# A change to a kernel

A Trainium2 kernel in raw Bass. Each change is traced through the code before it is run; then its result is given, and at the end why.

## The inputs

From the reference program:

~~~python
kernel_name = 'mk_gnn_resnorm_d1_gnn_r32_f2cac2'
_drawn_inputs = setup_inputs
def setup_inputs(seed: int=0):
    np.random.seed(seed)
    _w = jnp.asarray
    def _rec_inputs():
        import jax
        import jax.numpy as jnp
        _gk = jax.random.key(seed)
        x = -0.000202 + 1 * jax.random.normal(jax.random.fold_in(_gk, 1), (50000, 256), jnp.float32)
        src = jax.random.randint(jax.random.fold_in(_gk, 2), (50000,), 0, 50000, jnp.int32)
        dst = jnp.minimum((50000 * jax.random.uniform(jax.random.fold_in(_gk, 3), (50000,)) ** 2.0).astype(jnp.int32), 49999)
        _o = jnp.argsort(dst, stable=True)
        src = src[_o]
        dst = dst[_o]
        edge_attr_64 = -5.3897e-05 + 0.999841 * jax.random.normal(jax.random.fold_in(_gk, 12), (50000, 64), jnp.float32)
        edge_weight1 = jax.random.uniform(jax.random.fold_in(_gk, 13), (50000, 1), jnp.float32, 0.0, 0.999998)
        return (x, src, dst, edge_attr_64, edge_weight1)
    x, src, dst, edge_attr_64, edge_weight1 = _rec_inputs()
    def _L0_gnn_setup():
        import jax, jax.numpy as jnp
        import numpy as np
        LOG2 = float(np.log(2.0))
        def ssp(x):
            return jax.nn.softplus(x) - LOG2
        N_ATOMS, N_EDGES, N_HF, N_RBF = (25000, 12500, 256, 64)
        key = jax.random.key(seed)
        ks = jax.random.split(key, 16)
        s = 1.0 / np.sqrt(N_HF)
        sr = 1.0 / np.sqrt(N_RBF)
        return {'x': jax.random.normal(ks[0], (N_ATOMS, N_HF), jnp.float32), 'rbf': jax.random.normal(ks[1], (N_EDGES, N_RBF), jnp.float32), 'dist_cut': jax.random.uniform(ks[2], (N_EDGES, 1), jnp.float32), 'idx_i': jax.random.randint(ks[3], (N_EDGES,), 0, N_ATOMS), 'idx_j': jax.random.randint(ks[4], (N_EDGES,), 0, N_ATOMS), 'W_in2f': jax.random.normal(ks[5], (N_HF, N_HF), jnp.float32) * s, 'Wf1': jax.random.normal(ks[6], (N_RBF, N_HF), jnp.float32) * sr, 'bf1': jnp.zeros((N_HF,), jnp.float32), 'Wf2': jax.random.normal(ks[7], (N_HF, N_HF), jnp.float32) * s, 'bf2': jnp.zeros((N_HF,), jnp.float32), 'Wo1': jax.random.normal(ks[8], (N_HF, N_HF), jnp.float32) * s, 'bo1': jnp.zeros((N_HF,), jnp.float32), 'Wo2': jax.random.normal(ks[9], (N_HF, N_HF), jnp.float32) * s, 'bo2': jnp.zeros((N_HF,), jnp.float32)}
    _L0_gnn_all = _L0_gnn_setup()
    _L0_gnn_in = {k: v for k, v in _L0_gnn_all.items() if k in ('W_in2f', 'Wf1', 'bf1', 'Wf2', 'bf2', 'Wo1', 'bo1', 'Wo2', 'bo2')}
    del _L0_gnn_all
    return {'x': x, 'src': src, 'dst': dst, 'edge_attr_64': edge_attr_64, 'edge_weight1': edge_weight1, 'L0_gnn_W_in2f': _L0_gnn_in['W_in2f'], 'L0_gnn_Wf1': _L0_gnn_in['Wf1'], 'L0_gnn_bf1': _L0_gnn_in['bf1'], 'L0_gnn_Wf2': _L0_gnn_in['Wf2'], 'L0_gnn_bf2': _L0_gnn_in['bf2'], 'L0_gnn_Wo1': _L0_gnn_in['Wo1'], 'L0_gnn_bo1': _L0_gnn_in['bo1'], 'L0_gnn_Wo2': _L0_gnn_in['Wo2'], 'L0_gnn_bo2': _L0_gnn_in['bo2']}
def setup_inputs(seed=0):
    import zlib
    import numpy as np
    out = dict(_drawn_inputs(seed))
    spreads = {'L0_gnn_bf1': (0.0, 0.8),
     'L0_gnn_bf2': (0.0, 0.509),
     'L0_gnn_bo1': (0.0, 0.336),
     'L0_gnn_bo2': (0.0, 0.1)}
    factors = {}
    for name, (base, spread) in spreads.items():
        noise = np.random.default_rng([zlib.crc32(name.encode()), seed]).standard_normal(out[name].shape)
        drawn = base * np.exp(spread * noise) if base else spread * noise
        out[name] = jnp.asarray(drawn.astype(out[name].dtype))
    for name, factor in factors.items():
        out[name] = (out[name] * factor).astype(out[name].dtype)
    return out
~~~

## The kernel

This version passes the check below. Parts that the changes do not touch are left out, as marked.

~~~python
from contextlib import ExitStack
import concourse.bass as bass
from concourse import mybir
ALU = mybir.AluOpType
ACT = mybir.ActivationFunctionType
F32 = mybir.dt.float32
F32R = mybir.dt.float32r
I32 = mybir.dt.int32
P = 128
R = 4
RING = 8
EARLY = 22
LOG2 = 0.6931471805599453
EXP_CAP = 40.0
EPS = 1e-5
class Group:
    def __init__(self, number, parity, nth, rows):
        self.n, self.par, self.nth, self.rows = number, parity, nth, rows
        self.p = rows // R
        early = isinstance(number, int) and number < EARLY
        self.slot = number % RING if early else parity
        self.last = number - (RING if early else 2)
def wait(eng, sem, value):
    if isinstance(value, int) and value <= 0:
        return
    eng.wait_ge(sem, value)
def build(nc, t, out):
    N, D = t["x"].shape
    E = t["src"].shape[0]
    A = t["edge_attr_64"].shape[1]
    H = D // P
    ROWS = R * P
    assert D == 2 * P and 2 * A == P and E == N and E % R == 0
    G = -(-E // ROWS)
    TAIL = E - (G - 1) * ROWS
    def group(n):
        return Group(n, n % 2, n // 2 + 1, ROWS if n < G - 1 else TAIL)
    def run(eng, *stages, peel=0, start=0):
        lags = [lag for _, lag in stages]
        first = max(max(lags) + 2, peel, start)
        first += (G - 1 - first) % 2
        rounds = (G - 1 - first) // 2
        def straight(steps):
            for s in steps:
                for stage, lag in stages:
                    if 0 <= s - lag < G:
                        stage(group(s - lag))
        straight(range(start, first))
        with eng.Fori(0, rounds) as i:
            for u in range(2):
                for stage, lag in stages:
                    k = first + u - lag
                    stage(Group(i * 2 + k, k % 2, i + (k // 2 + 1), ROWS))
        straight(range(first + 2 * rounds, G + max(lags)))
    acc = nc.dram_tensor("acc", [N + 2 * P, D], F32, kind="Internal").ap()
    with ExitStack() as ctx:
        def sb(name, shape, dt=F32):
            return ctx.enter_context(nc.sbuf_tensor(name, shape, dt))
        def sem(name):
            return ctx.enter_context(nc.semaphore(name))
        bank = [ctx.enter_context(nc.psum_tensor(f"bank{i}", [P, 512], F32)) for i in range(8)]
        ident = sb("ident", [P, P])
        before = sb("before", [P, 3, P])
        ones = sb("ones", [2, P])
        ones_r = sb("ones_r", [2, P], F32R)
        w_in, wf2, wo1, wo2 = (sb(n, [P, H, D]) for n in ("w_in", "wf2", "wo1", "wo2"))
# ... lines 67 to 80 left out
        rows_f = sb("rows_f", [P, 2, ROWS])
        src_t, wgt_t = (sb(n, [P, R, G]) for n in ("src_t", "wgt_t"))
        spare_i = sb("spare_i", [P, 1], I32)
        spare_f = sb("spare_f", [P, 2])
        to_spare = sb("to_spare", [P, R, G])
        half = sb("half", [P, 1])
        neg_half = sb("neg_half", [P, R])
        CLEAR = 2
        zeros = sb("zeros", [P, 4 * D])
        attr = sb("attr", [P, 2, R, 2, A])
        srcb = sb("srcb", [P, 2, ROWS], I32)
        xg = [[sb(f"xg{u}{r}", [P, D]) for r in range(R)] for u in range(2)]
        dst_ix = [sb(f"dst_ix{u}", [P, R], I32) for u in range(2)]
        src_ix = [[sb(f"src_ix{k}{r}", [P, 1], I32) for r in range(R)] for k in range(RING)]
        x_h, x_l = (sb(n, [P, 2, H, R, P], F32R) for n in ("x_h", "x_l"))
        a_h, a_l = (sb(n, [P, R, P], F32R) for n in ("a_h", "a_l"))
        absz, expz, lnz, ssp = (sb(n, [P, H, 512]) for n in ("absz", "expz", "lnz", "ssp"))
        ssp_h, ssp_l = (sb(n, [P, 2, H, R, P], F32R) for n in ("ssp_h", "ssp_l"))
        same = sb("same", [P, 2, 2, 3, P], F32R)
        junk = sb("junk", [P, 2, 3, P])
        earlier = sb("earlier", [P, 2, R])
        move = sb("move", [P, R])
        h_sb, msg = (sb(n, [P, H, 512]) for n in ("h_sb", "msg"))
        msg_h, msg_l = (sb(n, [P, H, R, P], F32R) for n in ("msg_h", "msg_l"))
        m_h, m_l = (sb(n, [P, R, D], F32R) for n in ("m_h", "m_l"))
# ... lines 106 to 114 left out
        dve_own = sem("dve_own")
# ... lines 116 to 120 left out
        made = sem("made")
        cleared = sem("cleared")
        tab_ps = sem("tab_ps")
        tab_sb = sem("tab_sb")
# ... lines 125 to 130 left out
        added = sem("added")
        dst_in = [sem(f"dst_in{u}") for u in range(2)]
        src_ready = sem("src_ready")
        same_ready = sem("same_ready")
        earlier_ready, move_ready = sem("earlier_ready"), sem("move_ready")
        xt_ps = sem("xt_ps")
        xh_sb, xl_sb = sem("xh_sb"), sem("xl_sb")
        at_ps = sem("at_ps")
# ... lines 139 to 148 left out
        y_ps, y_sb = sem("y_ps"), sem("y_sb")
        pool_step, sp_step = sem("pool_step"), sem("sp_step")
# ... lines 151 to 160 left out
        SCATTERS_FROM = 9
        CAUGHT_UP = EARLY + 7
        assert (CAUGHT_UP - SCATTERS_FROM) * 5 // 2 >= (CAUGHT_UP - 6) * 2 + 1
        block = ctx.enter_context(nc.Block())
        CONSTS = 13
        CLEARS = N // P // CLEAR
        CLEARS_A_STEP = 20
# ... lines 168 to 170 left out
        def col(table, r, g):
            return table[0:g.p, r, bass.ds(g.n, 1)]
        @block.sync
        def _(sp):
# ... lines 175 to 200 left out
            def clear(g):
                if isinstance(g.n, int) and g.n * CLEARS_A_STEP <= CLEARS:
                    for c in range(g.n * CLEARS_A_STEP, min((g.n + 1) * CLEARS_A_STEP, CLEARS)):
                        sp.dma_start(acc[c * CLEAR * P:(c + 1) * CLEAR * P, :].rearrange("(p k) d -> p (k d)", k=CLEAR), zeros[:, 0:CLEAR * D]).then_inc(cleared, 16)
                    if (g.n + 1) * CLEARS_A_STEP > CLEARS:
                        rest = N + 2 * P - CLEARS * CLEAR * P
                        sp.dma_start(acc[CLEARS * CLEAR * P:N + 2 * P, :].rearrange("(p k) d -> p (k d)", k=4), zeros[0:rest // 4, 0:4 * D]).then_inc(cleared, 16)
            sp.wait_ge(zeros_made, 1)
            run(sp, (load_dst, 0), (load_attr, 0), (load_src, 2), (clear, 0), peel=CLEARS // CLEARS_A_STEP + 1)
            sp.wait_ge(added, 16 * R * G)
            def fetch_m(g):
                wait(sp, mt_ps, (g.n - 1) * H)
                sp.sem_inc(sp_step, 1)
                sp.dma_start(m_in[0:g.p, g.par].rearrange("p r d -> p (r d)"), rows_of(acc, g).rearrange("(p r) d -> p (r d)", r=R)).then_inc(m_got[g.par], 16)
            def fetch_x(g):
                wait(sp, res_sb, g.n - 1)
                sp.sem_inc(sp_step, 1)
                sp.dma_start(x_in[0:g.p, g.par].rearrange("p r d -> p (r d)"), rows_of(t["x"], g).rearrange("(p r) d -> p (r d)", r=R)).then_inc(x_got[g.par], 16)
            def store(g):
                wait(sp, norm_sb, g.n + 1)
                sp.sem_inc(sp_step, 1)
                sp.dma_start(rows_of(out, g).rearrange("(p r) d -> p (r d)", r=R), normed[0:g.p, g.par].rearrange("p r d -> p (r d)")).then_inc(stored[g.par], 16)
            run(sp, (fetch_m, 0), (fetch_x, 1), (store, 5))
            for u in range(2):
                sp.wait_ge(stored[u], 16 * len(range(u, G, 2)))
        @block.gpsimd
        def _(pool):
            pool.memset(ident[:], 0.0).then_inc(pool_step, 1)
            pool.memset(before[:], 1.0).then_inc(pool_step, 1)
            pool.memset(neg_half[:], -0.5).then_inc(made, 1)
            pool.memset(half[:], 0.5).then_inc(made, 1)
            pool.memset(ones[:], 1.0).then_inc(made, 1)
            pool.iota(spare_i[:], [[0, 1]], base=N, channel_multiplier=1).then_inc(made, 1)
            pool.wait_ge(pool_step, 2)
            pool.affine_select(out=ident[:], in_=ident[:], compare_op=ALU.not_equal, fill=1.0, base=0,
                               pattern=[[-1, P]], channel_multiplier=1).then_inc(made, 1)
            for k in (0, 2):
                pool.affine_select(out=before[:, k], in_=before[:, k], compare_op=ALU.is_gt, fill=0.0, base=0,
                                   pattern=[[-1, P]], channel_multiplier=1).then_inc(made, 1)
            pool.memset(zeros[:], 0.0).then_inc(zeros_made, 1)
            def gather(r):
                def stage(g):
                    pool.wait_ge(dst_in[g.par], g.nth * 16)
                    wait(pool, xt_ps, (g.n - 1) * 2)
                    pool.sem_inc(pool_step, 1)
                    pool.indirect_dma_start(xg[g.par][r][0:g.p, :], None, t["x"],
                                            bass.IndirectOffsetOnAxis(ap=dst_ix[g.par][0:g.p, r:r + 1], axis=0)).then_inc(xg_in[g.par][r], 16)
                return stage
            def scatter(r):
                def stage(g):
                    if isinstance(g.n, int) and g.n == 0 and r == 0:
                        pool.wait_ge(cleared, 16 * (CLEARS + 1))
                    wait(pool, src_ready, g.n + 1)
                    wait(pool, y_sb, g.n * 2 + r // 2 + 1)
                    if r % 2 == 0:
                        wait(pool, added, (g.n * R + r) * 16)
                    pool.sem_inc(pool_step, 1)
                    pool.indirect_dma_start(acc, bass.IndirectOffsetOnAxis(ap=src_ix[g.slot][r][0:g.p, :], axis=0),
                                            sums[g.slot][0:g.p, r], None, compute_op=ALU.add).then_inc(added, 16)
                return stage
            pairs = 0
# ... lines 262 to 267 left out
                            scatter(pair % 2 * 2 + k)(group(pair // 2))
                    gather(r)(group(s))
                pairs = pairs_now
            run(pool, (scatter(2), 6), (scatter(3), 6), (gather(0), 0), (gather(1), 0), (scatter(0), 5), (scatter(1), 5),
                (gather(2), 0), (gather(3), 0), start=CAUGHT_UP)
            def norm(g):
                pool.wait_ge(veps_sb, g.n + 1)
                pool.tensor_tensor(rstd[0:g.p, g.par], veps[0:g.p, g.par], neg_half[0:g.p], ALU.pow).then_inc(rstd_sb, 1)
                pool.wait_ge(rstd_sb, g.n + 1)
                if not isinstance(g.n, int) or g.n >= 2:
                    pool.wait_ge(stored[g.par], (g.nth - 1) * 16)
                pool.sem_inc(pool_step, 1)
                for r in range(R):
                    last = pool.tensor_scalar(normed[0:g.p, g.par, r], res[0:g.p, g.par, r], neg_mean[0:g.p, g.par, r:r + 1],
                                              rstd[0:g.p, g.par, r:r + 1], ALU.add, ALU.mult)
                last.then_inc(norm_sb, 1)
            run(pool, (norm, 0))
        @block.tensor
        def _(pe):
            pe.wait_ge(made, 7)
            pe.wait_ge(rows_cast, 1)
            for k in range(2):
                if k == 1:
# ... lines 291 to 296 left out
                for k in range(H):
                    last = pe.matmul(bank[3][:, 2 * m:2 * m + 2], wf2[:, k, m * P:(m + 1) * P], bf1_two[:, k], start=k == 0, stop=k == H - 1)
            last.then_inc(bias_ps, 1)
            pe.wait_ge(tab_sb, 2)
            def three(o, stat_h, stat_l, mov_h, mov_l):
                terms = [ab for sh, sl, mh, ml in zip(stat_h, stat_l, mov_h, mov_l) for ab in ((sh, mh), (sh, ml), (sl, mh))]
                for n, (a, b) in enumerate(terms):
# ... lines 304 to 306 left out
                def stage(g):
                    for k in range(2):
                        pe.wait_ge(xg_in[g.par][2 * q + k], g.nth * 16)
                    wait(pe, xl_sb, (g.n - 1) * 2 + q + 1)
                    for h in range(H):
                        for k in range(2):
                            c = (h * 2 + k) * P
                            last = pe.transpose(bank[q][:, c:c + g.p], xg[g.par][2 * q + k][0:g.p, h * P:(h + 1) * P], ident[0:g.p, 0:g.p])
                    last.then_inc(xt_ps, 1)
# ... lines 316 to 334 left out
            def h_of(m):
                def stage(g):
                    if m == 0:
                        pe.wait_ge(xl_sb, g.n * 2 + 2)
                    wait(pe, h_kept, g.n * H + m)
                    transposed(m, bank[4][:].rearrange("f (r e) -> f r e", r=R)[:, :, 0:g.p], w_in_h, w_in_l,
                               [x_h[:, g.par, k, :, 0:g.p] for k in range(H)], [x_l[:, g.par, k, :, 0:g.p] for k in range(H)]).then_inc(h_ps, 1)
                return stage
            def w_of(m):
                def stage(g):
                    if m == 0:
                        pe.wait_ge(sspl_sb, g.n * H + H)
                    wait(pe, msg_sb, g.n * H + m)
                    transposed(m, bank[5][:].rearrange("f (r e) -> f r e", r=R)[:, :, 0:g.p], wf2_h, wf2_l,
                               [ssp_h[:, g.par, k, :, 0:g.p] for k in range(H)], [ssp_l[:, g.par, k, :, 0:g.p] for k in range(H)]).then_inc(w_ps, 1)
                return stage
            def out1(q):
                def stage(g):
                    if q == 0:
                        pe.wait_ge(msgl_sb, g.n * H + H)
                    wait(pe, ml_sb, g.n * R + 2 * q)
                    for k in range(2):
                        last = three(bank[6][0:g.p, k * D:(k + 1) * D],
                                     [msg_h[:, h, 2 * q + k, 0:g.p] for h in range(H)], [msg_l[:, h, 2 * q + k, 0:g.p] for h in range(H)],
                                     [wo1_h[:, h] for h in range(H)], [wo1_l[:, h] for h in range(H)])
                    last.then_inc(m_ps, 1)
                return stage
            def summed(q):
                def stage(g):
                    pe.wait_ge(ml_sb, g.n * R + 2 * q + 2)
                    if q == 0:
                        pe.wait_ge(same_ready, g.n * R + R)
                    wait(pe, y_sb, g.n * 2 + q)
                    for k in range(2):
                        o = bank[7][0:g.p, k * D:(k + 1) * D]
                        terms = [(b, m, r) for b, r in (((0, 2 * q), (1, 2 * q + 1)) if k == 0 else ((2, 2 * q + 1),)) for m in (m_h, m_l)]
                        for n, (b, m, r) in enumerate(terms):
                            last = pe.matmul(o, same[0:g.p, g.par, q, b, 0:g.p], m[0:g.p, r], start=n == 0, stop=n == len(terms) - 1)
                    last.then_inc(y_ps, 1)
                return stage
            pe.wait_ge(const_made, 1)
            run(pe, (w_of(1), 2), (turn_a, 0), (summed(0), 3), (h_of(0), 1), (summed(1), 3), (filter1, 0), (turn_x(0), 0),
                (out1(0), 2), (turn_x(1), 0), (w_of(0), 1), (h_of(1), 1), (out1(1), 2))
            def turn2(g):
                pe.wait_ge(m_got[g.par], g.nth * 16)
                wait(pe, ssp2_sb, (g.n - 1) * H)
# ... lines 381 to 391 left out
                            pe.matmul(o, ssp2[:, g.par, h, 2 * q + k, 0:g.p], wo2[:, h, :], start=h == 0, stop=False)
                        last = pe.matmul(o, ones_r[:, 0:g.p], bo2_hl[:], start=False, stop=True)
                    last.then_inc(o_ps, 1)
            run(pe, (turn2, 0), (out2, 1))
        @block.scalar
        def _(act):
            act.preload_act_table_set("natural_log_exp_and_others")
            def high(out_, in_, done):
                act.activation(out_, in_, ACT.Copy).then_inc(done, 1)
            def x_high(q):
                def stage(g):
                    act.wait_ge(xt_ps, g.n * 2 + q + 1)
                    wait(act, h_ps, (g.n - 1) * H)
                    high(x_h[:, g.par, :, 2 * q:2 * q + 2, 0:g.p], bank[q][:].rearrange("f (h k e) -> f h k e", h=H, k=2)[:, :, :, 0:g.p], xh_sb)
                return stage
# ... lines 407 to 410 left out
            def absolute(h):
                def stage(g):
                    act.wait_ge(z_ps, g.n + 1)
                    act.activation(absz[:, h], bank[2 + h][:], ACT.Abs, bias=bf1[:, h:h + 1]).then_inc(abs_sb, 1)
                return stage
            def expo(h):
                def stage(g):
                    act.wait_ge(abs_sb, g.n * H + h + 1)
                    act.activation(expz[:, h], absz[:, h], ACT.Exp, scale=-1.0).then_inc(exp_sb, 1)
                return stage
            def loga(h):
                def stage(g):
                    act.wait_ge(exp_sb, g.n * H + h + 1)
                    wait(act, ssp_sb, (g.n - 1) * H + h + 1)
                    act.activation(lnz[:, h], expz[:, h], ACT.Ln, bias=half[:], scale=0.5).then_inc(ln_sb, 1)
                return stage
            def ssp_high(h):
                def stage(g):
                    act.wait_ge(ssp_sb, g.n * H + h + 1)
                    wait(act, w_ps, (g.n - 1) * H)
                    high(ssp_h[:, g.par, h], ssp[:, h].rearrange("m (r e) -> m r e", r=R), ssph_sb)
                return stage
            def keep_h(m):
                def stage(g):
                    act.wait_ge(h_ps, g.n * H + m + 1)
                    wait(act, msg_sb, (g.n - 1) * H + m + 1)
                    act.activation(h_sb[:, m], bank[4][:], ACT.Copy).then_inc(h_kept, 1)
                return stage
            def msg_high(m):
                def stage(g):
                    act.wait_ge(msg_sb, g.n * H + m + 1)
                    wait(act, m_ps, g.n * 2)
                    high(msg_h[:, m], msg[:, m].rearrange("f (r e) -> f r e", r=R), msgh_sb)
                return stage
            def m_high(q):
                def stage(g):
                    act.wait_ge(m_ps, g.n * 2 + q + 1)
                    wait(act, y_ps, (g.n - 1) * 2 + q + 1)
                    for k in range(2):
                        r = 2 * q + k
                        act.activation(m_h[0:g.p, r], bank[6][0:g.p, k * D:(k + 1) * D], ACT.Copy, scale=col(wgt_t, r, g)).then_inc(mh_sb, 1)
                return stage
            def keep_y(q):
                def stage(g):
                    act.wait_ge(y_ps, g.n * 2 + q + 1)
                    wait(act, added, (g.last * R + 2 * q + 2) * 16)
                    act.activation(sums[g.slot][0:g.p, 2 * q:2 * q + 2].rearrange("e k d -> e (k d)"), bank[7][0:g.p], ACT.Copy).then_inc(y_sb, 1)
                return stage
            act.wait_ge(const_made, 1)
            run(act, (keep_y(0), 4), (msg_high(1), 3), (ssp_high(0), 2), (ssp_high(1), 2), (keep_h(0), 2), (absolute(0), 1),
                (absolute(1), 1), (expo(0), 1), (m_high(0), 3), (keep_y(1), 4), (expo(1), 1), (x_high(0), 1), (loga(0), 1),
                (loga(1), 1), (x_high(1), 1), (keep_h(1), 2), (m_high(1), 3), (a_high, 0), (msg_high(0), 2), peel=EARLY + 4)
            def softplus2(g):
                for h in range(H):
                    act.wait_ge(cap2, g.n * H + h + 1)
# ... lines 466 to 474 left out
                    last = act.activation(squares[0:g.p, r // 2, r % 2 * D:(r % 2 + 1) * D], res[0:g.p, g.par, r], ACT.Square,
                                          bias=neg_mean[0:g.p, g.par, r:r + 1], accum_out=square[0:g.p, g.par, r:r + 1])
                last.then_inc(square_sb, 1)
            run(act, (softplus2, 0), (deviation, 2))
        @block.vector
        def _(dve):
            dve.memset(rows_i[:], 0).then_inc(dve_own, 1)
            dve.memset(rows_f[:, 1], 0.0).then_inc(dve_own, 1)
            dve.wait_ge(dve_own, 2)
            dve.sem_inc(rows_zero, 1)
            dve.wait_ge(rows_in, 16 * 4)
            dve.tensor_copy(rows_f[:, 0], rows_i[:]).then_inc(rows_cast, 1)
            dve.wait_ge(made, 7)
            dve.tensor_copy(spare_f[:, 0:1], spare_i[:]).then_inc(dve_own, 1)
            dve.tensor_scalar(spare_f[:, 1:2], spare_i[:], float(P), None, ALU.add).then_inc(dve_own, 1)
            for k, table in enumerate((src_t, wgt_t)):
                dve.wait_ge(tab_ps, k + 1)
                dve.tensor_copy(table[:].rearrange("p r g -> p (r g)"), bank[k][:, 0:R * G]).then_inc(dve_own, 1)
            dve.wait_ge(dve_own, 6)
            for k in range(2):
                dve.tensor_scalar(to_spare[:, k::2], src_t[:, k::2], -1.0, spare_f[:, k:k + 1], ALU.mult, ALU.add).then_inc(tab_sb, 1)
            def low(out_, whole, high, done, count=1):
                dve.tensor_tensor(out_, whole, high.bitcast(F32), ALU.subtract).then_inc(done, count)
            dve.wait_ge(const_in, 16 * CONSTS)
            for k in range(2):
                dve.tensor_copy(bf1_two[:, :, k], bf1[:]).then_inc(dve_own, 1)
            dve.wait_ge(dve_own, 8)
            dve.sem_inc(two_made, 1)
            for w, wh in ((w_in, w_in_h), (wf2, wf2_h), (wo1, wo1_h), (wf1, wf1_h), (bo2, bo2_h)):
                dve.tensor_copy(wh[:], w[:]).then_inc(dve_own, 1)
            dve.tensor_copy(wf1_hl[0:A], wf1[0:A]).then_inc(dve_own, 1)
            dve.tensor_copy(ones_r[:], ones[:]).then_inc(dve_own, 1)
            dve.tensor_scalar(neg_bf1[:], bf1[:], -1.0, None, ALU.mult).then_inc(dve_own, 1)
            dve.tensor_scalar(bo1_less[:], bo1[:], LOG2, None, ALU.subtract).then_inc(dve_own, 1)
            dve.wait_ge(dve_own, 17)
            for w, wh, wl in ((w_in, w_in_h, w_in_l), (wf2, wf2_h, wf2_l), (wo1, wo1_h, wo1_l), (bo2, bo2_h, bo2_l)):
                low(wl[:], w[:], wh[:], dve_own)
            low(wf1_hl[A:P], wf1[A:P], wf1_h[A:P], dve_own)
            dve.wait_ge(bias_ps, 1)
            dve.tensor_tensor(bias_w[:], bf2[:], bank[3][:, 0:2 * H:2], ALU.add).then_inc(dve_own, 1)
            dve.wait_ge(dve_own, 23)
            dve.tensor_scalar(bo2[:], bo2_l[:].bitcast(F32), ident[0:2, 1:2], None, ALU.mult).then_inc(dve_own, 1)
            dve.wait_ge(dve_own, 24)
            dve.scalar_tensor_tensor(out=bo2_hl[:], in0=bo2_h[:].bitcast(F32), scalar=ident[0:2, 0:1], in1=bo2[:],
                                     op0=ALU.mult, op1=ALU.add).then_inc(const_made, 1)
            def x_low(q):
                def stage(g):
                    dve.wait_ge(xh_sb, g.n * 2 + q + 1)
                    wait(dve, h_ps, (g.n - 1) * H)
                    low(x_l[:, g.par, :, 2 * q:2 * q + 2, 0:g.p], bank[q][:].rearrange("f (h k e) -> f h k e", h=H, k=2)[:, :, :, 0:g.p],
                        x_h[:, g.par, :, 2 * q:2 * q + 2, 0:g.p], xl_sb)
                return stage
# ... lines 527 to 530 left out
            def compare(g):
                dve.wait_ge(srcb_in[g.par], g.nth * 16)
                wait(dve, y_ps, (g.n - 1) * 2)
                sources = srcb[0:g.p, g.par, 0:R * g.p].rearrange("x (e r) -> x r e", r=R)
                blocks = ((0, slice(0, 1)), (1, slice(1, 3)))
                for q in range(2):
                    for k, b in blocks:
                        dve.tensor_scalar(same[0:g.p, g.par, q, b, 0:g.p], sources[:, 2 * q:2 * q + 1 + k], col(src_t, 2 * q + k, g), None,
                                          ALU.is_equal).then_inc(same_ready, 1)
                dve.wait_ge(same_ready, g.n * R + R)
                for q in range(2):
                    for k, b in blocks:
                        dve.tensor_tensor_reduce(out=junk[0:g.p, q, b, 0:g.p], in0=same[0:g.p, g.par, q, b, 0:g.p].bitcast(F32),
                                                 in1=before[0:g.p, b, 0:g.p], scale=1.0, scalar=0.0, op0=ALU.mult, op1=ALU.add,
                                                 accum_out=earlier[0:g.p, g.par, 2 * q + k:2 * q + k + 1]).then_inc(earlier_ready, 1)
            def target(g):
                dve.wait_ge(earlier_ready, g.n * R + R)
                dve.scalar_tensor_tensor(out=move[0:g.p], in0=earlier[0:g.p, g.par], scalar=0.0,
                                         in1=to_spare[0:g.p, :, bass.ds(g.n, 1)].squeeze(2), op0=ALU.is_gt, op1=ALU.mult).then_inc(move_ready, 1)
                dve.wait_ge(move_ready, g.n + 1)
                wait(dve, added, (g.last + 1) * R * 16)
                for r in range(R):
                    last = dve.tensor_tensor(src_ix[g.slot][r][0:g.p], move[0:g.p, r:r + 1], col(src_t, r, g), ALU.add)
                last.then_inc(src_ready, 1)
            def message(m):
                def stage(g):
                    dve.wait_ge(h_kept, g.n * H + m + 1)
                    dve.wait_ge(w_ps, g.n * H + m + 1)
                    wait(dve, msgl_sb, (g.n - 1) * H + m + 1)
                    dve.scalar_tensor_tensor(out=msg[:, m], in0=bank[5][:], scalar=bias_w[:, m:m + 1], in1=h_sb[:, m],
                                             op0=ALU.add, op1=ALU.mult).then_inc(msg_sb, 1)
                return stage
            def msg_low(m):
                def stage(g):
                    dve.wait_ge(msgh_sb, g.n * H + m + 1)
                    wait(dve, m_ps, g.n * 2)
                    low(msg_l[:, m], msg[:, m].rearrange("f (r e) -> f r e", r=R), msg_h[:, m], msgl_sb)
                return stage
            def m_low(q):
                def stage(g):
                    wait(dve, y_ps, (g.n - 1) * 2 + q + 1)
                    dve.wait_ge(mh_sb, g.n * R + 2 * q + 2)
                    for k in range(2):
                        r = 2 * q + k
                        dve.scalar_tensor_tensor(out=m_l[0:g.p, r], in0=bank[6][0:g.p, k * D:(k + 1) * D], scalar=col(wgt_t, r, g),
                                                 in1=m_h[0:g.p, r].bitcast(F32), op0=ALU.mult, op1=ALU.subtract).then_inc(ml_sb, 1)
                return stage
            def softplus(h):
                def stage(g):
                    dve.wait_ge(ln_sb, g.n * H + h + 1)
                    wait(dve, sspl_sb, (g.n - 1) * H + h + 1)
                    dve.scalar_tensor_tensor(out=ssp[:, h], in0=bank[2 + h][:], scalar=neg_bf1[:, h:h + 1], in1=lnz[:, h],
                                             op0=ALU.max, op1=ALU.add).then_inc(ssp_sb, 1)
                return stage
            def ssp_low(h):
                def stage(g):
                    dve.wait_ge(ssph_sb, g.n * H + h + 1)
                    wait(dve, w_ps, (g.n - 1) * H)
                    low(ssp_l[:, g.par, h], ssp[:, h].rearrange("m (r e) -> m r e", r=R), ssp_h[:, g.par, h], sspl_sb)
                return stage
            run(dve, (m_low(0), 3), (message(0), 2), (x_low(0), 1), (softplus(0), 1), (softplus(1), 1), (x_low(1), 1),
                (m_low(1), 3), (message(1), 2), (a_low, 0), (msg_low(0), 2), (target, 3), (msg_low(1), 2), (ssp_low(0), 1),
                (ssp_low(1), 1), (compare, 2), peel=EARLY + 3)
            def cap_2(g):
                for h in range(H):
                    dve.wait_ge(mt_ps, g.n * H + h + 1)
# ... lines 597 to 604 left out
            def residual(g):
# ... lines 606 to 614 left out
                dve.wait_ge(res_sb, g.n + 1)
                dve.tensor_scalar(neg_mean[0:g.p, g.par], total[0:g.p, g.par], -1.0 / D, None, ALU.mult).then_inc(mean_sb, 1)
            def variance(g):
                dve.wait_ge(square_sb, g.n + 1)
                dve.tensor_scalar(veps[0:g.p, g.par], square[0:g.p, g.par], 1.0 / D, EPS, ALU.mult, ALU.add).then_inc(veps_sb, 1)
            run(dve, (cap_2, 0), (variance, 3), (residual, 2), (softplus_2, 0))
_OUT = (50000, 256)
def kernel(**inputs):
    import numpy as np
# ... lines 624 to 627 left out
    for name, value in inputs.items():
        a = np.ascontiguousarray(value)
        arrays[f"in_{name}"] = a
        t[name] = nc.dram_tensor(f"in_{name}", a.shape, mybir.dt.from_np(a.dtype), kind="ExternalInput").ap()
    out = nc.dram_tensor("out_0", _OUT, F32, kind="ExternalOutput").ap()
# ... lines 633 to 635 left out
~~~

## The check

Each version is built for the chip and then run in the instruction-level simulator with its race detector on. The run must end, and the outputs must be finite and agree with the reference within bounds. A version can fail by a data race, a semaphore race, a deadlock, NaN or inf, wrong values, a read of memory that it has not written, or a refusal by the build. The simulator fills memory that was never written with NaN and refuses most reads of bytes that still belong to an earlier tile. The race detector takes semaphore waits and drains, with what follows from them, as order. Queue order serves between TensorE's matmuls and transposes, except in the row-tile case below; on another engine it does not order a compute instruction's write after an earlier compute instruction's read, whatever the distance. It also counts as data races, when nothing orders them, two engines on one PSUM bank and 32-partition quadrant, reads included; two matmuls from different row tiles of one tiling mode into one bank and quadrant; and two Pool instructions in which different Q7 cores both read or both write the same 16 partitions, the cores being counted from each operand's start partition. A wait on an engine's compute instruction covers its earlier compute instructions. Most reads of SBUF or PSUM bytes last written under another tensor's name are refused, padding included.

## Change 1, to the kernel above

~~~diff
--- before.py
+++ after.py
@@ -52,7 +52,7 @@
                     k = first + u - lag
                     stage(Group(i * 2 + k, k % 2, i + (k // 2 + 1), ROWS))
         straight(range(first + 2 * rounds, G + max(lags)))
-    acc = nc.dram_tensor("acc", [N + 2 * P, D], F32, kind="Internal").ap()
+    acc = nc.dram_tensor("acc", [N + R * P, D], F32, kind="Internal").ap()
     with ExitStack() as ctx:
         def sb(name, shape, dt=F32):
             return ctx.enter_context(nc.sbuf_tensor(name, shape, dt))
@@ -60,7 +60,7 @@
             return ctx.enter_context(nc.semaphore(name))
         bank = [ctx.enter_context(nc.psum_tensor(f"bank{i}", [P, 512], F32)) for i in range(8)]
         ident = sb("ident", [P, P])
-        before = sb("before", [P, 3, P])
+        later = sb("later", [P, R, P])
         ones = sb("ones", [2, P])
         ones_r = sb("ones_r", [2, P], F32R)
         w_in, wf2, wo1, wo2 = (sb(n, [P, H, D]) for n in ("w_in", "wf2", "wo1", "wo2"))
@@ -81,7 +81,7 @@
         rows_f = sb("rows_f", [P, 2, ROWS])
         src_t, wgt_t = (sb(n, [P, R, G]) for n in ("src_t", "wgt_t"))
         spare_i = sb("spare_i", [P, 1], I32)
-        spare_f = sb("spare_f", [P, 2])
+        spare_f = sb("spare_f", [P, R])
         to_spare = sb("to_spare", [P, R, G])
         half = sb("half", [P, 1])
         neg_half = sb("neg_half", [P, R])
@@ -91,14 +91,14 @@
         srcb = sb("srcb", [P, 2, ROWS], I32)
         xg = [[sb(f"xg{u}{r}", [P, D]) for r in range(R)] for u in range(2)]
         dst_ix = [sb(f"dst_ix{u}", [P, R], I32) for u in range(2)]
-        src_ix = [[sb(f"src_ix{k}{r}", [P, 1], I32) for r in range(R)] for k in range(RING)]
+        src_ix = [sb(f"src_ix{k}", [P, R], I32) for k in range(RING)]
         x_h, x_l = (sb(n, [P, 2, H, R, P], F32R) for n in ("x_h", "x_l"))
         a_h, a_l = (sb(n, [P, R, P], F32R) for n in ("a_h", "a_l"))
         absz, expz, lnz, ssp = (sb(n, [P, H, 512]) for n in ("absz", "expz", "lnz", "ssp"))
         ssp_h, ssp_l = (sb(n, [P, 2, H, R, P], F32R) for n in ("ssp_h", "ssp_l"))
-        same = sb("same", [P, 2, 2, 3, P], F32R)
-        junk = sb("junk", [P, 2, 3, P])
-        earlier = sb("earlier", [P, 2, R])
+        FROM = [0, 4, 7, 9]
+        same = sb("same", [P, 2, R * (R + 1) // 2, P], F32R)
+        alike = sb("alike", [P, 2, R])
         move = sb("move", [P, R])
         h_sb, msg = (sb(n, [P, H, 512]) for n in ("h_sb", "msg"))
         msg_h, msg_l = (sb(n, [P, H, R, P], F32R) for n in ("msg_h", "msg_l"))
@@ -132,7 +132,7 @@
         dst_in = [sem(f"dst_in{u}") for u in range(2)]
         src_ready = sem("src_ready")
         same_ready = sem("same_ready")
-        earlier_ready, move_ready = sem("earlier_ready"), sem("move_ready")
+        move_ready = sem("move_ready")
         xt_ps = sem("xt_ps")
         xh_sb, xl_sb = sem("xh_sb"), sem("xl_sb")
         at_ps = sem("at_ps")
@@ -203,8 +203,8 @@
                     for c in range(g.n * CLEARS_A_STEP, min((g.n + 1) * CLEARS_A_STEP, CLEARS)):
                         sp.dma_start(acc[c * CLEAR * P:(c + 1) * CLEAR * P, :].rearrange("(p k) d -> p (k d)", k=CLEAR), zeros[:, 0:CLEAR * D]).then_inc(cleared, 16)
                     if (g.n + 1) * CLEARS_A_STEP > CLEARS:
-                        rest = N + 2 * P - CLEARS * CLEAR * P
-                        sp.dma_start(acc[CLEARS * CLEAR * P:N + 2 * P, :].rearrange("(p k) d -> p (k d)", k=4), zeros[0:rest // 4, 0:4 * D]).then_inc(cleared, 16)
+                        for a, b in ((CLEARS * CLEAR * P, N), (N, N + R * P)):
+                            sp.dma_start(acc[a:b, :].rearrange("(p k) d -> p (k d)", k=4), zeros[0:(b - a) // 4, 0:4 * D]).then_inc(cleared, 16)
             sp.wait_ge(zeros_made, 1)
             run(sp, (load_dst, 0), (load_attr, 0), (load_src, 2), (clear, 0), peel=CLEARS // CLEARS_A_STEP + 1)
             sp.wait_ge(added, 16 * R * G)
@@ -226,7 +226,7 @@
         @block.gpsimd
         def _(pool):
             pool.memset(ident[:], 0.0).then_inc(pool_step, 1)
-            pool.memset(before[:], 1.0).then_inc(pool_step, 1)
+            pool.memset(later[:], 1.0).then_inc(pool_step, 1)
             pool.memset(neg_half[:], -0.5).then_inc(made, 1)
             pool.memset(half[:], 0.5).then_inc(made, 1)
             pool.memset(ones[:], 1.0).then_inc(made, 1)
@@ -234,9 +234,8 @@
             pool.wait_ge(pool_step, 2)
             pool.affine_select(out=ident[:], in_=ident[:], compare_op=ALU.not_equal, fill=1.0, base=0,
                                pattern=[[-1, P]], channel_multiplier=1).then_inc(made, 1)
-            for k in (0, 2):
-                pool.affine_select(out=before[:, k], in_=before[:, k], compare_op=ALU.is_gt, fill=0.0, base=0,
-                                   pattern=[[-1, P]], channel_multiplier=1).then_inc(made, 1)
+            pool.affine_select(out=later[:, 0], in_=later[:, 0], compare_op=ALU.is_ge, fill=0.0, base=0,
+                               pattern=[[1, P]], channel_multiplier=-1).then_inc(made, 1)
             pool.memset(zeros[:], 0.0).then_inc(zeros_made, 1)
             def gather(r):
                 def stage(g):
@@ -249,13 +248,13 @@
             def scatter(r):
                 def stage(g):
                     if isinstance(g.n, int) and g.n == 0 and r == 0:
-                        pool.wait_ge(cleared, 16 * (CLEARS + 1))
+                        pool.wait_ge(cleared, 16 * (CLEARS + 2))
                     wait(pool, src_ready, g.n + 1)
                     wait(pool, y_sb, g.n * 2 + r // 2 + 1)
-                    if r % 2 == 0:
-                        wait(pool, added, (g.n * R + r) * 16)
+                    if r == 0:
+                        wait(pool, added, g.n * R * 16)
                     pool.sem_inc(pool_step, 1)
-                    pool.indirect_dma_start(acc, bass.IndirectOffsetOnAxis(ap=src_ix[g.slot][r][0:g.p, :], axis=0),
+                    pool.indirect_dma_start(acc, bass.IndirectOffsetOnAxis(ap=src_ix[g.slot][0:g.p, r:r + 1], axis=0),
                                             sums[g.slot][0:g.p, r], None, compute_op=ALU.add).then_inc(added, 16)
                 return stage
             pairs = 0
@@ -268,7 +267,9 @@
                             scatter(pair % 2 * 2 + k)(group(pair // 2))
                     gather(r)(group(s))
                 pairs = pairs_now
-            run(pool, (scatter(2), 6), (scatter(3), 6), (gather(0), 0), (gather(1), 0), (scatter(0), 5), (scatter(1), 5),
+            for r in (2, 3):
+                scatter(r)(group(CAUGHT_UP - 6))
+            run(pool, (gather(0), 0), (gather(1), 0), (scatter(0), 5), (scatter(1), 5), (scatter(2), 5), (scatter(3), 5),
                 (gather(2), 0), (gather(3), 0), start=CAUGHT_UP)
             def norm(g):
                 pool.wait_ge(veps_sb, g.n + 1)
@@ -284,7 +285,7 @@
             run(pool, (norm, 0))
         @block.tensor
         def _(pe):
-            pe.wait_ge(made, 7)
+            pe.wait_ge(made, 6)
             pe.wait_ge(rows_cast, 1)
             for k in range(2):
                 if k == 1:
@@ -297,7 +298,7 @@
                 for k in range(H):
                     last = pe.matmul(bank[3][:, 2 * m:2 * m + 2], wf2[:, k, m * P:(m + 1) * P], bf1_two[:, k], start=k == 0, stop=k == H - 1)
             last.then_inc(bias_ps, 1)
-            pe.wait_ge(tab_sb, 2)
+            pe.wait_ge(tab_sb, R)
             def three(o, stat_h, stat_l, mov_h, mov_l):
                 terms = [ab for sh, sl, mh, ml in zip(stat_h, stat_l, mov_h, mov_l) for ab in ((sh, mh), (sh, ml), (sl, mh))]
                 for n, (a, b) in enumerate(terms):
@@ -366,10 +367,12 @@
                         pe.wait_ge(same_ready, g.n * R + R)
                     wait(pe, y_sb, g.n * 2 + q)
                     for k in range(2):
+                        b = 2 * q + k
                         o = bank[7][0:g.p, k * D:(k + 1) * D]
-                        terms = [(b, m, r) for b, r in (((0, 2 * q), (1, 2 * q + 1)) if k == 0 else ((2, 2 * q + 1),)) for m in (m_h, m_l)]
-                        for n, (b, m, r) in enumerate(terms):
-                            last = pe.matmul(o, same[0:g.p, g.par, q, b, 0:g.p], m[0:g.p, r], start=n == 0, stop=n == len(terms) - 1)
+                        for a in range(b + 1):
+                            for m in (m_h, m_l):
+                                last = pe.matmul(o, same[0:g.p, g.par, FROM[a] + b - a, 0:g.p], m[0:g.p, a],
+                                                 start=a == 0 and m is m_h, stop=a == b and m is m_l)
                     last.then_inc(y_ps, 1)
                 return stage
             pe.wait_ge(const_made, 1)
@@ -445,7 +448,7 @@
             def m_high(q):
                 def stage(g):
                     act.wait_ge(m_ps, g.n * 2 + q + 1)
-                    wait(act, y_ps, (g.n - 1) * 2 + q + 1)
+                    wait(act, y_ps, g.n * 2)
                     for k in range(2):
                         r = 2 * q + k
                         act.activation(m_h[0:g.p, r], bank[6][0:g.p, k * D:(k + 1) * D], ACT.Copy, scale=col(wgt_t, r, g)).then_inc(mh_sb, 1)
@@ -484,21 +487,21 @@
             dve.sem_inc(rows_zero, 1)
             dve.wait_ge(rows_in, 16 * 4)
             dve.tensor_copy(rows_f[:, 0], rows_i[:]).then_inc(rows_cast, 1)
-            dve.wait_ge(made, 7)
-            dve.tensor_copy(spare_f[:, 0:1], spare_i[:]).then_inc(dve_own, 1)
-            dve.tensor_scalar(spare_f[:, 1:2], spare_i[:], float(P), None, ALU.add).then_inc(dve_own, 1)
+            dve.wait_ge(made, 6)
+            for r in range(R):
+                dve.tensor_scalar(spare_f[:, r:r + 1], spare_i[:], float(r * P), None, ALU.add).then_inc(dve_own, 1)
             for k, table in enumerate((src_t, wgt_t)):
                 dve.wait_ge(tab_ps, k + 1)
                 dve.tensor_copy(table[:].rearrange("p r g -> p (r g)"), bank[k][:, 0:R * G]).then_inc(dve_own, 1)
-            dve.wait_ge(dve_own, 6)
-            for k in range(2):
-                dve.tensor_scalar(to_spare[:, k::2], src_t[:, k::2], -1.0, spare_f[:, k:k + 1], ALU.mult, ALU.add).then_inc(tab_sb, 1)
+            dve.wait_ge(dve_own, 8)
+            for r in range(R):
+                dve.tensor_scalar(to_spare[:, r], src_t[:, r], -1.0, spare_f[:, r:r + 1], ALU.mult, ALU.add).then_inc(tab_sb, 1)
             def low(out_, whole, high, done, count=1):
                 dve.tensor_tensor(out_, whole, high.bitcast(F32), ALU.subtract).then_inc(done, count)
             dve.wait_ge(const_in, 16 * CONSTS)
             for k in range(2):
                 dve.tensor_copy(bf1_two[:, :, k], bf1[:]).then_inc(dve_own, 1)
-            dve.wait_ge(dve_own, 8)
+            dve.wait_ge(dve_own, 10)
             dve.sem_inc(two_made, 1)
             for w, wh in ((w_in, w_in_h), (wf2, wf2_h), (wo1, wo1_h), (wf1, wf1_h), (bo2, bo2_h)):
                 dve.tensor_copy(wh[:], w[:]).then_inc(dve_own, 1)
@@ -506,15 +509,15 @@
             dve.tensor_copy(ones_r[:], ones[:]).then_inc(dve_own, 1)
             dve.tensor_scalar(neg_bf1[:], bf1[:], -1.0, None, ALU.mult).then_inc(dve_own, 1)
             dve.tensor_scalar(bo1_less[:], bo1[:], LOG2, None, ALU.subtract).then_inc(dve_own, 1)
-            dve.wait_ge(dve_own, 17)
+            dve.wait_ge(dve_own, 19)
             for w, wh, wl in ((w_in, w_in_h, w_in_l), (wf2, wf2_h, wf2_l), (wo1, wo1_h, wo1_l), (bo2, bo2_h, bo2_l)):
                 low(wl[:], w[:], wh[:], dve_own)
             low(wf1_hl[A:P], wf1[A:P], wf1_h[A:P], dve_own)
             dve.wait_ge(bias_ps, 1)
             dve.tensor_tensor(bias_w[:], bf2[:], bank[3][:, 0:2 * H:2], ALU.add).then_inc(dve_own, 1)
-            dve.wait_ge(dve_own, 23)
+            dve.wait_ge(dve_own, 25)
             dve.tensor_scalar(bo2[:], bo2_l[:].bitcast(F32), ident[0:2, 1:2], None, ALU.mult).then_inc(dve_own, 1)
-            dve.wait_ge(dve_own, 24)
+            dve.wait_ge(dve_own, 26)
             dve.scalar_tensor_tensor(out=bo2_hl[:], in0=bo2_h[:].bitcast(F32), scalar=ident[0:2, 0:1], in1=bo2[:],
                                      op0=ALU.mult, op1=ALU.add).then_inc(const_made, 1)
             def x_low(q):
@@ -532,26 +535,17 @@
                 dve.wait_ge(srcb_in[g.par], g.nth * 16)
                 wait(dve, y_ps, (g.n - 1) * 2)
                 sources = srcb[0:g.p, g.par, 0:R * g.p].rearrange("x (e r) -> x r e", r=R)
-                blocks = ((0, slice(0, 1)), (1, slice(1, 3)))
-                for q in range(2):
-                    for k, b in blocks:
-                        dve.tensor_scalar(same[0:g.p, g.par, q, b, 0:g.p], sources[:, 2 * q:2 * q + 1 + k], col(src_t, 2 * q + k, g), None,
-                                          ALU.is_equal).then_inc(same_ready, 1)
+                for a in range(R):
+                    dve.scalar_tensor_tensor(out=same[0:g.p, g.par, FROM[a]:FROM[a] + R - a, 0:g.p], in0=sources[:, a:R],
+                                             scalar=col(src_t, a, g), in1=later[0:g.p, 0:R - a, 0:g.p], op0=ALU.is_equal, op1=ALU.mult,
+                                             accum_out=alike[0:g.p, g.par, a:a + 1]).then_inc(same_ready, 1)
+            def target(g):
                 dve.wait_ge(same_ready, g.n * R + R)
-                for q in range(2):
-                    for k, b in blocks:
-                        dve.tensor_tensor_reduce(out=junk[0:g.p, q, b, 0:g.p], in0=same[0:g.p, g.par, q, b, 0:g.p].bitcast(F32),
-                                                 in1=before[0:g.p, b, 0:g.p], scale=1.0, scalar=0.0, op0=ALU.mult, op1=ALU.add,
-                                                 accum_out=earlier[0:g.p, g.par, 2 * q + k:2 * q + k + 1]).then_inc(earlier_ready, 1)
-            def target(g):
-                dve.wait_ge(earlier_ready, g.n * R + R)
-                dve.scalar_tensor_tensor(out=move[0:g.p], in0=earlier[0:g.p, g.par], scalar=0.0,
+                dve.scalar_tensor_tensor(out=move[0:g.p], in0=alike[0:g.p, g.par], scalar=1.0,
                                          in1=to_spare[0:g.p, :, bass.ds(g.n, 1)].squeeze(2), op0=ALU.is_gt, op1=ALU.mult).then_inc(move_ready, 1)
                 dve.wait_ge(move_ready, g.n + 1)
                 wait(dve, added, (g.last + 1) * R * 16)
-                for r in range(R):
-                    last = dve.tensor_tensor(src_ix[g.slot][r][0:g.p], move[0:g.p, r:r + 1], col(src_t, r, g), ALU.add)
-                last.then_inc(src_ready, 1)
+                dve.tensor_tensor(src_ix[g.slot][0:g.p], move[0:g.p], src_t[0:g.p, :, bass.ds(g.n, 1)].squeeze(2), ALU.add).then_inc(src_ready, 1)
             def message(m):
                 def stage(g):
                     dve.wait_ge(h_kept, g.n * H + m + 1)
@@ -568,7 +562,7 @@
                 return stage
             def m_low(q):
                 def stage(g):
-                    wait(dve, y_ps, (g.n - 1) * 2 + q + 1)
+                    wait(dve, y_ps, g.n * 2)
                     dve.wait_ge(mh_sb, g.n * R + 2 * q + 2)
                     for k in range(2):
                         r = 2 * q + k
~~~

### Trace

1. Hunks, in order.
 - `acc` grows from N+256 to N+512 rows.
 - `before` [P,3,P] becomes `later` [P,4,P].
 - `spare_f` becomes [P,4].
 - `src_ix` becomes one [P,4] tensor per ring slot.
 - `same` holds 10 blocks through `FROM`. `junk` and `earlier` go, and `alike` comes.
 - Semaphore `earlier_ready` goes.
 - The tail clear becomes two DMAs, and `cleared` is awaited at CLEARS+2.
 - One `affine_select` replaces two, so `made` is awaited at 6.
 - `scatter` waits on `added` only at r == 0, and takes its offsets from `src_ix[g.slot][0:g.p, r:r+1]`.
 - Pool's run has all four scatters at lag 5, with two peeled scatters in front.
 - PE waits `tab_sb` for R. `summed` takes blocks a ≤ b.
 - `m_high` and `m_low` wait `y_ps` for g*2.
 - `dve_own` constants move by 2. `compare` and `target` are rewritten.

2. Clears. CLEARS = 50000//128//2 = 195, which covers 49920 rows. The first extra DMA has 80 rows over 20 partitions, and the second has 512 rows over 128. That makes 195+2 DMAs, which matches `16 * (CLEARS + 2)`. The largest spare row is N+127+384 = N+511, inside `acc`.

3. Setup counts.
 - `made`: neg_half, half, ones, iota, ident, later = 6.
 - `dve_own`: 2 memsets + 4 `spare_f` + 2 tables = 8; +2 `bf1_two` = 10; +5+4 = 19; +5 lows and `bias_w` = 25; `bo2` = 26.
 - `tab_sb`: 4.
 Each awaited constant agrees. `later` is filled by the Pool memset (`pool_step` 2) before the select, and DVE has waited `made` 6 before `compare` reads it.

4. Does the new mask give the right totals? `later[:,0]` keeps e - x >= 0, and the other blocks are ones. Output (e,b) sums every a < b, plus x <= e at a = b: a prefix sum in (r, e) order. The last occurrence of a source holds the total. `alike` counts itself and later equals, provided `accum_out` adds, which the Trainium skill does not say for this form. Under that reading `alike > 1` sends every other occurrence to its own spare row N + r*128 + p, so the four scatters of one group hit distinct rows. `FROM[a]+b-a` runs 0..3, 4..6, 7..8, 9, and every block is written.

5. Reuse on DVE and PE.
 - `compare(g)` waits `y_ps` for (g-1)*2, so both `summed` stages of g-2 have finished with this parity of `same`.
 - `alike` of g is read in `target(g)` at step g+3, which waits `move_ready`; `compare(g+2)` rewrites it at step g+4.
 - `summed(1)` now reads `m_h` blocks 0 and 1 too, and the wait `y_ps, g.n * 2` requires `summed(1)` of g-1 before any overwrite, for `m_l` likewise.

6. Can the stronger `y_ps` wait close a cycle? `m_high(0)` of g at ACT step g+3 needs `summed(1)` of g-1, which needs `y_sb` from `keep_y(0)` of g-1. That stage is first in the same ACT step. `summed(1)` of g-1 sits in PE step g+2, after `h_of(0)` of g+1, which needs `x_low(1)` of g+1 in DVE step g+2. No link points back to ACT's `m_high(0)` of g.

7. Pool order. At step s = 29, scatter group 24 follows the peeled scatters 2 and 3 of group 23. Scatters 2 and 3 of group s-5 need `keep_y(1)` of s-5 at ACT step s-1, which depends on gathers up to s-1 only. No cycle appears.

8. Who else consumes intermediate values of `added`? The old scatter waited at r = 0 and r = 2, so at most one pair was in flight and `added` = (4n+2)*16 could only mean that scatters 0 and 1 of n had finished. Now all four of group n are issued after one wait for n*64. `target` uses (g.last+1)*64, all four, which stays unambiguous. `keep_y` is not in the diff: `wait(act, added, (g.last * R + 2 * q + 2) * 16)`. With q = 0 and g = 30, `g.last` = 28 and the wait is for 114*16 = 1824. Group 28 starts from 112*16 = 1792, and its four DMAs each add 16, so 32 of 64 satisfies it.

9. Can those 32 come from other increments than scatters 0 and 1? The DMA page of the Trainium skill says that a DMA's engines finish independently, and that DMAs in flight sharing one semaphore can fill each other's count. Parts of all four can reach 1824 while scatter 0 still reads `sums[0][:, 0]`. `keep_y(0)` of group 30 then writes `sums[0][:, 0:2]`, slot = parity 0, the same bytes.

10. Does another chain already prove group 28 complete before `keep_y(0)` of 30?
 - ACT: `keep_y(1)` of 29 waits (27*4+4)*16 = 1792, through group 27 only.
 - DVE: `target(30)` waits 29*64, but at step 33 it comes after both `m_low` stages of 30, and `summed(0)` needs only `m_low(0)` and `compare(30)`. `target(29)`, in front of `compare(30)`, waits 28*64, through group 27.
 - Pool to PE: `summed(0)` of 30 is in PE step 33, after `turn_x(1)` of 32. That needs `gather(2)` of 32, issued after `scatter(0)` of 27, which waited 27*64, through group 26.
 None covers group 28, so the half-count wait is the only guard. In the early ring `g.last` = g-8 and slack may hide it; that schedule is partly left out, but steady groups do not depend on it.

11. `keep_y(1)` waits all four increments of `g.last`, which is unambiguous; only q = 0 is open.

12. Forecast: counts, rows, masks and waits elsewhere close. The certain fault is the `added` wait in `keep_y(0)`, at a value that any of four concurrent scatters can reach. It is met as an ambiguous semaphore wait; the overwrite of `sums` under an in-flight scatter is the data race behind it and could be named instead. A semaphore race is the expected first report.

Verdict before the run: it fails with a semaphore race (chance of passing: 6 in 100).

### Result

The version failed with a semaphore race.

~~~text
SemaphoreRace: Activation (I-4713) waits for semaphore $125 added >= 1312, which can be met by Pool (I-1704) (incremented it to 1264), Pool (I-1710) (incremented it to 1280), Pool (I-1729) (incremented it to 1296), Pool (I-1735) (incremented it to 1312) and also by Pool (I-1704) (incremented it to 1264), Pool (I-1710) (incremented it to 1280), Pool (I-1753) (incremented it to 1328), Pool (I-1759) (incremented it to 1344): on hardware the wait may pass after either.
~~~

## Trying a fix

Steps 8 to 10 found it: 1312 is 82*16, the `keep_y(0)` wait of group 22 with `g.last` 20. Pool I-1729 and I-1735 are scatters 0 and 1 of group 20; I-1753 and I-1759, scatters 2 and 3, can fill that count instead.

~~~diff
--- before.py
+++ after.py
@@ -457,5 +457,5 @@
                 def stage(g):
                     act.wait_ge(y_ps, g.n * 2 + q + 1)
-                    wait(act, added, (g.last * R + 2 * q + 2) * 16)
+                    wait(act, added, (g.last + 1) * R * 16)
                     act.activation(sums[g.slot][0:g.p, 2 * q:2 * q + 2].rearrange("e k d -> e (k d)"), bank[7][0:g.p], ACT.Copy).then_inc(y_sb, 1)
                 return stage
~~~

Both `keep_y` stages now wait for every scatter of `g.last`; the next group's scatters are issued only after the same count, so no other increments can fill it. The risk is a deadlock, since `keep_y(0)` waits longer. Scatters of g-2 stand in Pool step g+3, and the gathers before them need turns only through g+1, while `keep_y(0)` of g is in ACT step g+4. The left-out early schedule and `accum_out` remain smaller risks. Chance of passing: 86 in 100.

The patched version passed the check.

The pass confirms that waiting for all four scatters of `g.last` removes the ambiguity, with no deadlock in the early schedule, which the forecast left as a risk because its lines are left out; nothing was run on a chip. The patch cures the fault. It gives up `keep_y(0)` writing blocks 0 and 1 while scatters 2 and 3 of `g.last` are in flight; the regrouped scatters stay. No other printed wait on `added` uses a half count.

## Why change 1 failed

For a wait for at least a count of DMA increments, as here, that no other chain already proves met, an uncounted increment is safe only when it is ordered after the wait or after the increments that the wait counted. Scatters 2 and 3 of `g.last` are ordered after neither. Before the change, scatter 2 waited for `(g.n * R + r) * 16`, which put both behind the half count.

A chip could be harmed. The Trainium skill's DMA page says that DMAs in flight sharing a semaphore can fill each other's count. For group 22 itself, slot 0 was last used by group 16; from group 24 on, `sums` can be overwritten under a scatter still reading it (not run).

The trace in hindsight. The forecast was right, and steps 8 and 9 decided it: the half count at q = 0 against four scatters in flight. Step 8's group 30 is a later instance of the wait that was reported at group 22. Step 10's remark that early slack may hide it fits a first report at group 22, the first outside the early ring, though the early pairing lines are left out.

Step 4 left the reading of `accum_out` open; the patched version passes with it, so the simulator's result agrees with that reading. The overwrite of `sums` in step 12 is the same fault, and the patched wait closes it too.

To carry over. When a change drops a wait between DMAs that share a completion semaphore, recheck every wait on that semaphore: unless another chain already proves the wait met, each increment that the wait does not count must be ordered after the wait or after the increments that it counts.
